# More split buffers for the first key units, an in-place post-mix normalisation, and separate output buffers in the final layernorm

A Trainium2 kernel in raw Bass, reviewed for correctness before it was run.

## The reference

~~~python
import numpy as np
import jax
import jax.numpy as jnp
def _softmax(x, axis=-1):
    return jax.nn.softmax(x, axis=axis)
def _gelu(x):
    return jax.nn.gelu(x, approximate=True)
def _silu(x):
    return jax.nn.silu(x)
def _sigmoid(x):
    return jax.nn.sigmoid(x)
def _layernorm(x, axis=-1, eps=1e-05):
    m = jnp.mean(x, axis=axis, keepdims=True)
    v = jnp.var(x, axis=axis, keepdims=True)
    return (x - m) / jnp.sqrt(v + eps)
def _scatter_add(tgt, idx, src, axis=0):
    return tgt.at[idx].add(src)
def _segment_sum(src, seg, n):
    return jax.ops.segment_sum(src, seg, n)
kernel_name = 'mk_decoder_postln_d1_seqx_r4_80d229'
def setup_inputs(seed: int=0):
    np.random.seed(seed)
    _w = jnp.asarray
    def _rec_inputs():
        import jax
        import jax.numpy as jnp
        _rk = jax.random.key(seed)
        x = -0.0002928 + 1 * jax.random.normal(jax.random.fold_in(_rk, 1), (8, 512, 256), jnp.float32)
        _lenS = 512 - jax.random.randint(jax.random.fold_in(_rk, 7), (8,), 0, max(1, 512 // 4) + 1, jnp.int32)
        _lenS2 = 1601 - jax.random.randint(jax.random.fold_in(_rk, 8), (8,), 0, max(1, 1601 // 4) + 1, jnp.int32)
        _ctx_1024P = jax.random.normal(jax.random.fold_in(_rk, 11), (8, 16, 256), jnp.float32)
        _ctx_1024c = jax.random.dirichlet(jax.random.fold_in(_rk, 511), 0.3 * jnp.ones((16,), jnp.float32), (8, 1601))
        _ctx_1024t = jnp.einsum('bsk,bkd->bsd', _ctx_1024c, _ctx_1024P)
        _ctx_1024t = _ctx_1024t * jax.lax.rsqrt(jnp.mean(jnp.square(_ctx_1024t)) + 1e-12) * 0.953939
        ctx_1024 = -1.39393e-06 + 0.999914 * (_ctx_1024t + 0.3 * jax.random.normal(jax.random.fold_in(_rk, 611), (8, 1601, 256), jnp.float32))
        return (x, ctx_1024)
    x, ctx_1024 = _rec_inputs()
    def _L0_attn_setup():
        import jax, jax.numpy as jnp
        import numpy as np
        import math
        B, L, D, MAXL = (4, 1024, 256, 4096)
        def _shift1(a):
            return jnp.concatenate([jnp.zeros_like(a[:, :1]), a[:, :-1]], axis=1)
        key = jax.random.key(seed)
        ks = jax.random.split(key, 12)
        s = 0.02
        def w(k, shape):
            return jax.random.normal(k, shape, jnp.float32) * s
        return {'x': jax.random.normal(ks[0], (B, L, D), jnp.float32), 'pos_phases': jax.random.normal(ks[1], (MAXL, D), jnp.float32) * math.pi, 'Wpv': w(ks[2], (D, D)), 'bpv': jnp.zeros((D,), jnp.float32), 'Wk': w(ks[3], (D, D)), 'bk': jnp.zeros((D,), jnp.float32), 'Wkv': w(ks[4], (D, D)), 'bkv': jnp.zeros((D,), jnp.float32), 'Wg1': w(ks[5], (2 * D, D)), 'bg1': jnp.zeros((D,), jnp.float32), 'Wg2': w(ks[6], (D, 1)), 'bg2': jnp.zeros((1,), jnp.float32), 'Wb1': w(ks[7], (D, D // 2)), 'bb1': jnp.zeros((D // 2,), jnp.float32), 'Wb2': w(ks[8], (D // 2, 2)), 'bb2': jnp.zeros((2,), jnp.float32), 'ln_g': jnp.ones((D,), jnp.float32), 'ln_b': jnp.zeros((D,), jnp.float32), 'Wo': w(ks[9], (D, D)), 'bo': jnp.zeros((D,), jnp.float32)}
    _L0_attn_all = _L0_attn_setup()
    _L0_attn_in = {k: v for k, v in _L0_attn_all.items() if k in ('pos_phases', 'Wpv', 'bpv', 'Wk', 'bk', 'Wkv', 'bkv', 'Wg1', 'bg1', 'Wg2', 'bg2', 'Wb1', 'bb1', 'Wb2', 'bb2', 'ln_g', 'ln_b', 'Wo', 'bo')}
    del _L0_attn_all
    def _L0_xattn_setup():
        import jax, jax.numpy as jnp
        import numpy as np
        import math
        D_MODEL = 256
        N_HEADS = 16
        D_HEAD = D_MODEL // N_HEADS
        key = jax.random.key(seed)
        ks = jax.random.split(key, 11)
        N, L, S = (2, 512, 512)
        inp = {'queries': jax.random.normal(ks[0], (N, L, D_MODEL), dtype=jnp.float32), 'keys': jax.random.normal(ks[1], (N, S, D_MODEL), dtype=jnp.float32), 'values': jax.random.normal(ks[2], (N, S, D_MODEL), dtype=jnp.float32), 'Wq': jax.random.normal(ks[3], (D_MODEL, N_HEADS * D_HEAD), dtype=jnp.float32) / math.sqrt(D_MODEL), 'bq': jnp.zeros((N_HEADS * D_HEAD,), dtype=jnp.float32), 'Wk': jax.random.normal(ks[4], (D_MODEL, N_HEADS * D_HEAD), dtype=jnp.float32) / math.sqrt(D_MODEL), 'bk': jnp.zeros((N_HEADS * D_HEAD,), dtype=jnp.float32), 'Wv': jax.random.normal(ks[5], (D_MODEL, N_HEADS * D_HEAD), dtype=jnp.float32) / math.sqrt(D_MODEL), 'bv': jnp.zeros((N_HEADS * D_HEAD,), dtype=jnp.float32), 'Wo': jax.random.normal(ks[6], (N_HEADS * D_HEAD, D_MODEL), dtype=jnp.float32) / math.sqrt(N_HEADS * D_HEAD), 'bo': jnp.zeros((D_MODEL,), dtype=jnp.float32)}
        return inp
    _L0_xattn_all = _L0_xattn_setup()
    _L0_xattn_in = {k: v for k, v in _L0_xattn_all.items() if k in ('Wq', 'bq', 'Wk', 'bk', 'Wv', 'bv', 'Wo', 'bo')}
    del _L0_xattn_all
    def _L0_ffn_setup():
        import jax, jax.numpy as jnp
        import numpy as np
        NEG_INF = jnp.float32(-1000000000.0)
        def _router(x, Wr, br, top_k=2):
            logits = jnp.einsum('bsd,de->bse', x, Wr) + br
            _, top_idx = jax.lax.top_k(logits, top_k)
            num_experts = logits.shape[-1]
            mask = jnp.any(top_idx[..., None] == jnp.arange(num_experts), axis=-2)
            sparse_logits = jnp.where(mask, logits, NEG_INF)
            weights = jax.nn.softmax(sparse_logits, axis=-1)
            return (weights, top_idx, mask)
        key = jax.random.key(seed)
        ks = jax.random.split(key, 8)
        B, S, D, E, H = (4, 512, 256, 8, 1024)
        sd = 1.0 / np.sqrt(D)
        sh = 1.0 / np.sqrt(H)
        x = jax.random.normal(ks[0], (B, S, D), dtype=jnp.float32)
        Wr = jax.random.normal(ks[1], (D, E), dtype=jnp.float32) * sd
        br = jnp.zeros((E,), dtype=jnp.float32)
        W1 = jax.random.normal(ks[2], (E, D, H), dtype=jnp.float32) * sd
        b1 = jnp.zeros((E, H), dtype=jnp.float32)
        W2 = jax.random.normal(ks[3], (E, H, D), dtype=jnp.float32) * sh
        b2 = jnp.zeros((E, D), dtype=jnp.float32)
        return {'x': x, 'Wr': Wr, 'br': br, 'W1': W1, 'b1': b1, 'W2': W2, 'b2': b2}
    _L0_ffn_all = _L0_ffn_setup()
    _L0_ffn_in = {k: v for k, v in _L0_ffn_all.items() if k in ('Wr', 'br', 'W1', 'b1', 'W2', 'b2')}
    del _L0_ffn_all
    return {'x': x, 'ctx_1024': ctx_1024, 'L0_attn_pos_phases': _L0_attn_in['pos_phases'], 'L0_attn_Wpv': _L0_attn_in['Wpv'], 'L0_attn_bpv': _L0_attn_in['bpv'], 'L0_attn_Wk': _L0_attn_in['Wk'], 'L0_attn_bk': _L0_attn_in['bk'], 'L0_attn_Wkv': _L0_attn_in['Wkv'], 'L0_attn_bkv': _L0_attn_in['bkv'], 'L0_attn_Wg1': _L0_attn_in['Wg1'], 'L0_attn_bg1': _L0_attn_in['bg1'], 'L0_attn_Wg2': _L0_attn_in['Wg2'], 'L0_attn_bg2': _L0_attn_in['bg2'], 'L0_attn_Wb1': _L0_attn_in['Wb1'], 'L0_attn_bb1': _L0_attn_in['bb1'], 'L0_attn_Wb2': _L0_attn_in['Wb2'], 'L0_attn_bb2': _L0_attn_in['bb2'], 'L0_attn_ln_g': _L0_attn_in['ln_g'], 'L0_attn_ln_b': _L0_attn_in['ln_b'], 'L0_attn_Wo': _L0_attn_in['Wo'], 'L0_attn_bo': _L0_attn_in['bo'], 'L0_xattn_Wq': _L0_xattn_in['Wq'], 'L0_xattn_bq': _L0_xattn_in['bq'], 'L0_xattn_Wk': _L0_xattn_in['Wk'], 'L0_xattn_bk': _L0_xattn_in['bk'], 'L0_xattn_Wv': _L0_xattn_in['Wv'], 'L0_xattn_bv': _L0_xattn_in['bv'], 'L0_xattn_Wo': _L0_xattn_in['Wo'], 'L0_xattn_bo': _L0_xattn_in['bo'], 'L0_ffn_Wr': _L0_ffn_in['Wr'], 'L0_ffn_br': _L0_ffn_in['br'], 'L0_ffn_W1': _L0_ffn_in['W1'], 'L0_ffn_b1': _L0_ffn_in['b1'], 'L0_ffn_W2': _L0_ffn_in['W2'], 'L0_ffn_b2': _L0_ffn_in['b2']}
def reference(x, ctx_1024, L0_attn_pos_phases, L0_attn_Wpv, L0_attn_bpv, L0_attn_Wk, L0_attn_bk, L0_attn_Wkv, L0_attn_bkv, L0_attn_Wg1, L0_attn_bg1, L0_attn_Wg2, L0_attn_bg2, L0_attn_Wb1, L0_attn_bb1, L0_attn_Wb2, L0_attn_bb2, L0_attn_ln_g, L0_attn_ln_b, L0_attn_Wo, L0_attn_bo, L0_xattn_Wq, L0_xattn_bq, L0_xattn_Wk, L0_xattn_bk, L0_xattn_Wv, L0_xattn_bv, L0_xattn_Wo, L0_xattn_bo, L0_ffn_Wr, L0_ffn_br, L0_ffn_W1, L0_ffn_b1, L0_ffn_W2, L0_ffn_b2):
    import jax
    import jax.numpy as jnp
    def _L0_attn_ref(x, pos_phases, Wpv, bpv, Wk, bk, Wkv, bkv, Wg1, bg1, Wg2, bg2, Wb1, bb1, Wb2, bb2, ln_g, ln_b, Wo, bo):
        import jax, jax.numpy as jnp
        import numpy as np
        import math
        B, L, D, MAXL = (4, 1024, 256, 4096)
        def _shift1(a):
            return jnp.concatenate([jnp.zeros_like(a[:, :1]), a[:, :-1]], axis=1)
        Bq, Lq, Dq = x.shape
        sqrtD = jnp.sqrt(jnp.float32(Dq))
        pp = pos_phases[:Lq]
        pos_cos, pos_sin = (jnp.cos(pp), jnp.sin(pp))
        pos_values = x @ Wpv + bpv
        pos_mem_cos = jnp.cumsum(pos_cos * pos_values, axis=1)
        pos_mem_sin = jnp.cumsum(pos_sin * pos_values, axis=1)
        pos_ret = (pos_cos * pos_mem_cos + pos_sin * pos_mem_sin) / sqrtD
        key_ph = jnp.tanh(x @ Wk + bk) * jnp.pi
        key_cos, key_sin = (jnp.cos(key_ph), jnp.sin(key_ph))
        kv_values = x @ Wkv + bkv
        x_shifted = _shift1(x)
        gate_in = jnp.concatenate([x, x_shifted], axis=-1)
        gh = jax.nn.gelu(gate_in @ Wg1 + bg1, approximate=False)
        value_gates = jax.nn.sigmoid(gh @ Wg2 + bg2)
        kc_s = _shift1(key_cos)
        ks_s = _shift1(key_sin)
        kv_mem_cos = jnp.cumsum(kc_s * kv_values * value_gates, axis=1)
        kv_mem_sin = jnp.cumsum(ks_s * kv_values * value_gates, axis=1)
        gate_cumsum = jnp.maximum(jnp.cumsum(value_gates, axis=1), 1.0)
        kv_ret = (key_cos * kv_mem_cos + key_sin * kv_mem_sin) / (jnp.sqrt(gate_cumsum) * sqrtD)
        bh = jax.nn.gelu(x @ Wb1 + bb1, approximate=False)
        bw = jax.nn.softmax(bh @ Wb2 + bb2, axis=-1)
        blended = bw[..., 0:1] * pos_ret + bw[..., 1:2] * kv_ret
        mu = jnp.mean(blended, axis=-1, keepdims=True)
        var = jnp.var(blended, axis=-1, keepdims=True)
        ln = (blended - mu) / jnp.sqrt(var + 1e-05) * ln_g + ln_b
        return x + ln @ Wo + bo
    def _L0_xattn_ref(queries, keys, values, Wq, bq, Wk, bk, Wv, bv, Wo, bo):
        import jax, jax.numpy as jnp
        import numpy as np
        import math
        D_MODEL = 256
        N_HEADS = 16
        D_HEAD = D_MODEL // N_HEADS
        N, L, _ = queries.shape
        S = keys.shape[1]
        H, D = (N_HEADS, D_HEAD)
        q = (queries @ Wq + bq).reshape(N, L, H, D)
        k = (keys @ Wk + bk).reshape(N, S, H, D)
        v = (values @ Wv + bv).reshape(N, S, H, D)
        sm = jnp.einsum('nlhd,nshd->nlhs', q, k) / math.sqrt(D)
        sm = jax.nn.softmax(sm, axis=1)
        attn = jnp.einsum('nlhs,nshd->nlhd', sm, v).reshape(N, L, H * D)
        return attn @ Wo + bo
    def _L0_ffn_ref(x, Wr, br, W1, b1, W2, b2):
        import jax, jax.numpy as jnp
        import numpy as np
        NEG_INF = jnp.float32(-1000000000.0)
        def _router(x, Wr, br, top_k=2):
            logits = jnp.einsum('bsd,de->bse', x, Wr) + br
            _, top_idx = jax.lax.top_k(logits, top_k)
            num_experts = logits.shape[-1]
            mask = jnp.any(top_idx[..., None] == jnp.arange(num_experts), axis=-2)
            sparse_logits = jnp.where(mask, logits, NEG_INF)
            weights = jax.nn.softmax(sparse_logits, axis=-1)
            return (weights, top_idx, mask)
        weights, top_idx, mask = _router(x, Wr, br, top_k=2)
        num_experts = W1.shape[0]
        out = jnp.zeros_like(x)
        for e in range(num_experts):
            h = jax.nn.relu(jnp.einsum('bsd,dh->bsh', x, W1[e]) + b1[e])
            y = jnp.einsum('bsh,hd->bsd', h, W2[e]) + b2[e]
            w = weights[:, :, e] * mask[:, :, e].astype(x.dtype)
            out = out + y * w[:, :, None]
        return out
    x = _layernorm(x + _L0_attn_ref(x, L0_attn_pos_phases, L0_attn_Wpv, L0_attn_bpv, L0_attn_Wk, L0_attn_bk, L0_attn_Wkv, L0_attn_bkv, L0_attn_Wg1, L0_attn_bg1, L0_attn_Wg2, L0_attn_bg2, L0_attn_Wb1, L0_attn_bb1, L0_attn_Wb2, L0_attn_bb2, L0_attn_ln_g, L0_attn_ln_b, L0_attn_Wo, L0_attn_bo), axis=-1)
    x = _layernorm(x + _L0_xattn_ref(x, ctx_1024, ctx_1024, L0_xattn_Wq, L0_xattn_bq, L0_xattn_Wk, L0_xattn_bk, L0_xattn_Wv, L0_xattn_bv, L0_xattn_Wo, L0_xattn_bo), axis=-1)
    x = _layernorm(x + _L0_ffn_ref(x, L0_ffn_Wr, L0_ffn_br, L0_ffn_W1, L0_ffn_b1, L0_ffn_W2, L0_ffn_b2), axis=-1)
    return x
_drawn_inputs = setup_inputs
def setup_inputs(seed=0):
    import zlib
    import numpy as np
    out = dict(_drawn_inputs(seed))
    spreads = {'L0_attn_bpv': (0.0, 0.1),
     'L0_attn_bk': (0.0, 0.625),
     'L0_attn_bkv': (0.0, 0.1),
     'L0_attn_bg1': (0.0, 0.8),
     'L0_attn_bb1': (0.0, 0.8),
     'L0_attn_bb2': (0.0, 0.473),
     'L0_attn_ln_g': (1.0, 0.2),
     'L0_attn_ln_b': (0.0, 0.1),
     'L0_attn_bo': (0.0, 0.1),
     'L0_xattn_bq': (0.0, 0.8),
     'L0_xattn_bk': (0.0, 0.1),
     'L0_xattn_bv': (0.0, 0.1),
     'L0_xattn_bo': (0.0, 0.1),
     'L0_ffn_br': (0.0, 0.1),
     'L0_ffn_b1': (0.0, 0.1),
     'L0_ffn_b2': (0.0, 0.1)}
    factors = {'L0_attn_Wg1': 8.0, 'L0_attn_Wg2': 8.0, 'L0_attn_Wb1': 8.0, 'L0_attn_Wb2': 5.955}
    for name, (base, spread) in spreads.items():
        noise = np.random.default_rng([zlib.crc32(name.encode()), seed]).standard_normal(out[name].shape)
        drawn = base * np.exp(spread * noise) if base else spread * noise
        out[name] = jnp.asarray(drawn.astype(out[name].dtype))
    for name, factor in factors.items():
        out[name] = (out[name] * factor).astype(out[name].dtype)
    return out
~~~

## The kernel before

This version passed the check below.

Parts that the change does not touch are left out, as marked.

~~~python
import math
from contextlib import ExitStack
import concourse.bass as bass
from concourse import mybir
P = 128
F32 = mybir.dt.float32
BF16 = mybir.dt.bfloat16
U32 = mybir.dt.uint32
I32 = mybir.dt.int32
ALU = mybir.AluOpType
ACT = mybir.ActivationFunctionType
AX_X = mybir.AxisListType.X
class Steps:
    def __init__(self, before):
        self.before, self.n = before, 0
    def next(self):
        self.n += 1
        return self.before + self.n
def last_user(k, buffer_of):
    same = [p for p, buf in enumerate(buffer_of) if buf == buffer_of[k]]
    before = [p for p in same if p < k]
    return (0, before[-1]) if before else (-1, same[-1])
def decoder_layer(nc, a, out):
    B, L, D = a["x"].shape
    SU = a["ctxT"].shape[-1]
    S_REAL = a["S_REAL"]
    H = 16
    DH = D // H
    C = D // P
    TT = L // P
    E = a["W1"].shape[0]
    HID = a["W1"].shape[-1]
    HC = HID // P
    GH = 4
    G = H // GH
    NG = B * G
    ST = -(-S_REAL // P)
    TAIL = S_REAL - (ST - 1) * P
    UT = SU // P
    UNITS, FIRST_UNITS = 2 * B, 3
    KC = SU // 2
    PARTS = 3
    Q_SLOTS = (0, 0, 1, 1, 0, 2)
    K_SLOTS = (0, 1, 0, 1, 2, 0)
    STACK = DH * len(Q_SLOTS)
    PAD = 32
    TWO_PI = 2 * math.pi
    TWO_PI_HI = 6.28125
    ROUND = 1.5 * 2.0 ** 23
    PI_DOWN = 3.1415925
    EPS = 1e-5
    SCALE = 1.0 / math.sqrt(DH)
    ROOT_D = math.sqrt(D)
    assert C == 2 and TT == 4 and B % 2 == 0 and G == 4 and E == 8
    q_parts = nc.dram_tensor("q_parts", [PARTS, B, D, L], BF16, kind="Internal").ap()
    k_parts = nc.dram_tensor("k_parts", [PARTS, UNITS, D, SU], BF16, kind="Internal").ap()
    v_all = nc.dram_tensor("v_all", [UNITS, G, P, UT * GH * DH], F32, kind="Internal").ap()
    attn_all = nc.dram_tensor("attn_all", [NG, P, L], F32, kind="Internal").ap()
    ROW = D + 2
    AT_DEST, AT_WEIGHT = D, D + 1
    TOKENS = B * L
    REGION = TOKENS + P
    NO_DEST = 4 * TOKENS
    NO_TILE = E * REGION
    TILES = 2 * TOKENS // P + E
    xs = nc.dram_tensor("xs", [E * REGION + P, ROW], F32, kind="Internal").ap()
    y_all = nc.dram_tensor("y_all", [2 * TOKENS, D], F32, kind="Internal").ap()
    x2_all = nc.dram_tensor("x2_all", [B, L, D], F32, kind="Internal").ap()
    x1_all = nc.dram_tensor("x1_all", [B, L, D], F32, kind="Internal").ap()
    with ExitStack() as top:
        def sem(name):
            return top.enter_context(nc.semaphore(name))
        def tensors(ctx):
            def sb(name, shape, dt=F32):
                return ctx.enter_context(nc.sbuf_tensor(name, shape, dt))
            return sb
        psum = top.enter_context(nc.psum_tensor("psum", [P, 8, 512], F32))
# ... lines 78 to 99 left out
        BO, XBO, XBV, _ = range(4)
        consts_loaded = sem("consts_loaded")
        N_CONSTS = 0
# ... lines 103 to 116 left out
        OPEN = 1
# ... lines 118 to 120 left out
        OPEN = 1
# ... lines 122 to 128 left out
        with ExitStack() as ctx:
# ... lines 130 to 160 left out
            kv_w = sb("kv_w", [P, L])
            mem_c = sb("mem_c", [P, C, L])
            mem_s = sb("mem_s", [P, C, L])
            pos_ret = sb("pos_ret", [P, C, L])
            kvg = sb("kvg", [P, C, L])
            blended = sb("blended", [P, C, L])
            centred = sb("centred", [P, C, L])
            squares = turns
            var_ln = sb("var_ln", [P, L])
            rstd_b = sb("rstd_b", [P, L])
            normed = sb("normed", [P, C, L])
            ln_t = sb("ln_t", [P, C, L])
            y = sb("y", [P, TT, D])
            stats = sb("stats", [P, TT, 6])
            moments = sb("moments", [P, TT, 2])
            rstd_ln = sb("rstd_ln", [P, TT])
            rstd = sb("rstd", [P, TT])
            x1 = sb("x1", [P, TT, D])
            x1t = sb("x1t", [P, C, L])
            q_f = sb("q_f", [P, C, L])
# ... lines 181 to 189 left out
            (phase_ready, gate_h_ready, blend_h_ready, gate_t_ready, key_trig_ready, act_abs, bexp_ready,
             bsum_r_ready, gate_rs_ready, act_ln, squares_ready, rstd_b_ready, ln_ready, rstd_ready,
             x1t_copied, q_copied) = (sem(n) for n in (
                 "phase_ready", "gate_h_ready", "blend_h_ready", "gate_t_ready", "key_trig_ready",
                 "act_abs", "bexp_ready", "bsum_r_ready", "gate_rs_ready", "act_ln",
                 "squares_ready", "rstd_b_ready", "ln_ready", "rstd_ready", "x1t_copied", "q_copied"))
            (dve_pos, dve_mix, pv_used, below_max_ready, gate_sum_ready, bsum_ready, kv_used,
             blended_ready, centred_ready, normed_ready, moments_ready, x1_ready) = (
# ... lines 198 to 215 left out
                (own_row[:], a["own_row"]),
                (tile_no[:], a["tile_no"]),
                (wg1[:], a["Wg1"].rearrange("(c p) d -> p c d", p=P)),
                (wb1[:], a["Wb1"].rearrange("(c p) d -> p c d", p=P)),
                (pos[:], a["posT"].rearrange("(c p) l -> p c l", p=P)),
            ] + [(t[:], a[n].rearrange("(c p) d -> p c d", p=P)) for t, n in (
                (wpv, "Wpv"), (wk, "Wk"), (wkv, "Wkv"), (wo, "Wo"), (wq, "xWq"))]
            N_CONSTS = 16 * len(consts)
            ct = sb("ct", [P, 2, C, SU])
            K_BUFS = C
            k_f, k_rest = mem_c[:, :, 0:KC], mem_s[:, :, 0:KC]
            k_out = sb("k_out", [P, K_BUFS, PARTS, KC], BF16)
            v_out = sb("v_out", [P, G, UT, GH * DH])
            xw_loaded, neg_bk_ready, kp_ready, k_copied, k_hi, k_mid, k_rest_ready, k_split = (
                sem(n) for n in ("xw_loaded", "neg_bk_ready", "kp_ready", "k_copied", "k_hi", "k_mid",
                                 "k_rest_ready", "k_split"))
            ct_loaded = (sem("ct_loaded0"), sem("ct_loaded1"))
            k_stored = [sem(f"k_stored{i}") for i in range(K_BUFS)]
            v_stored = sem("v_stored")
            vp_ready, v_copied = sem("vp_ready"), sem("v_copied")
            KJ = 2 * C
            VJ = (UT + 1) // 2
# ... lines 238 to 245 left out
            def first_units_pe(pe):
                pe.wait_ge(xw_loaded, 32)
                for u in range(FIRST_UNITS):
                    it, h = divmod(u, 2)
                    pe.wait_ge(ct_loaded[h], 16 * (it + 1))
                    for j in range(KJ):
                        co, s0 = j // 2, (j % 2) * KC
                        for k in range(C):
                            last = pe.matmul(psum[:, j % 4, 0:KC], xwk[:, k, co * P:(co + 1) * P],
                                             ct[:, h, k, s0:s0 + KC], start=k == 0, stop=k == C - 1)
                        last.then_inc(kp_ready, 1)
                    for j in range(VJ):
# ... lines 258 to 265 left out
                    pe.wait_ge(k_copied, KJ * (u + 1))
                    pe.wait_ge(v_copied, VJ * (u + 2))
            def first_units_act(act):
                act.wait_ge(neg_bk_ready, 1)
                act.wait_ge(blended_ready, B)
                for u in range(FIRST_UNITS):
                    it, h = divmod(u, 2)
                    def middle(j):
                        act.wait_ge(k_rest_ready, KJ * u + j + 1)
                        act.activation(k_out[:, j % K_BUFS, 1], k_rest[:, j % K_BUFS], ACT.Copy) \
                            .then_inc(k_mid, 1)
                    for j in range(KJ):
                        kb = j % K_BUFS
                        act.wait_ge(k_split, KJ * u + j - K_BUFS + 1 + K_BUFS)
                        act.wait_ge(kp_ready, KJ * u + j + 1)
                        act.activation(k_f[:, kb], psum[:, j % 4, 0:KC], ACT.Identity,
                                       bias=neg_bk[:, j // 2:j // 2 + 1], scale=-SCALE).then_inc(k_copied, 1)
                        wait(act, k_stored[kb], 16 * (KJ // K_BUFS * u + j // K_BUFS))
                        act.wait_ge(k_copied, KJ * u + j + 1)
                        act.activation(k_out[:, kb, 0], k_f[:, kb], ACT.Copy).then_inc(k_hi, 1)
                        if j:
                            middle(j - 1)
                    middle(KJ - 1)
            def first_units_pool(pool):
                for u in range(FIRST_UNITS):
                    it, h = divmod(u, 2)
                    for j in range(KJ):
                        kb = j % K_BUFS
                        pool.wait_ge(k_mid, KJ * u + j + 1)
                        pool.tensor_tensor(k_out[:, kb, 2], k_rest[:, kb], k_out[:, kb, 1],
                                           ALU.subtract).then_inc(k_split, 1)
                        wait_alone(pool, (k_split, KJ * u + j + 1 + K_BUFS))
                        co, s0 = j // 2, (j % 2) * KC
                        pool.dma_start(
                            k_parts[:, u, co * P:(co + 1) * P, s0:s0 + KC].rearrange("n p s -> p n s"),
                            k_out[:, kb]).then_inc(k_stored[kb], 16)
                    wait_alone(pool, (v_copied, VJ * (u + 2)))
                    pool.dma_start(v_all[u].rearrange("g p f -> p g f"),
                                   v_out[:].rearrange("p g t f -> p g (t f)")).then_inc(v_stored, 16)
                for i in range(K_BUFS):
                    pool.wait_ge(k_stored[i], 16 * FIRST_UNITS * KJ // K_BUFS)
                pool.wait_ge(v_stored, 16 * FIRST_UNITS)
            def first_units_v(v):
                v.tensor_scalar(neg_bk[:], cols[:, XBK:XBK + C], -SCALE, None, ALU.mult).then_inc(neg_bk_ready, 1)
                v.sem_inc(v_copied, VJ)
                v.sem_inc(k_split, K_BUFS)
                for u in range(FIRST_UNITS):
                    it, h = divmod(u, 2)
                    for j in range(KJ):
                        v.wait_ge(k_hi, KJ * u + j + 1)
                        kb = j % K_BUFS
                        v.tensor_tensor(k_rest[:, kb], k_f[:, kb], k_out[:, kb, 0], ALU.subtract) \
                            .then_inc(k_rest_ready, 1)
                    wait(v, v_stored, 16 * u)
                    for j in range(VJ):
                        v.wait_ge(vp_ready, VJ * u + j + 1)
                        n = min(2, UT - 2 * j)
                        for i in range(n):
                            last = v.tensor_tensor(
                                v_out[:, :, 2 * j + i, :],
                                psum[:, 4 + j % 4, i * D:(i + 1) * D].rearrange("p (g f) -> p g f", g=G),
                                rows[:, XBV, :].rearrange("p (g f) -> p g f", g=G), ALU.add)
                        last.then_inc(v_copied, 1)
            DVE_FRONT, DVE_END = 29, 4
# ... lines 330 to 337 left out
            with nc.Block() as block:
# ... lines 339 to 356 left out
                def _(pool):
# ... lines 358 to 371 left out
                    def step(c, it, h, front, mid, end):
# ... lines 373 to 379 left out
                        if end:
                            e = c - 2
                            wait_alone(pool, (x1_ready, e + 1))
                            pool.dma_start(x1_all[e].rearrange("(t p) d -> p t d", p=P), x1[:]).then_inc(x1_stored, 16)
                            wait_alone(pool, (q_stored, 16 * PARTS * e), (q_copied, e + 1 + OPEN))
                            pool.tensor_scalar(q_out[:, 0], q_f[:], 1.0, None, ALU.mult).then_inc(pool_split, 1)
                            pool.wait_ge(pool_split, 3 * e + 1)
                            pool.tensor_tensor(q_rest[:], q_f[:], q_out[:, 0], ALU.subtract).then_inc(pool_split, 1)
                            wait_alone(pool, (pool_split, 3 * e + 2))
                            pool.tensor_scalar(q_out[:, 1], q_rest[:], 1.0, None, ALU.mult).then_inc(pool_split, 1)
                            pool.wait_ge(pool_split, 3 * e + 3)
                            pool.tensor_tensor(q_out[:, 2], q_rest[:], q_out[:, 1], ALU.subtract).then_inc(q_split, 1)
                            wait_alone(pool, (q_split, e + 1 + OPEN))
                            for part in range(PARTS):
                                pool.dma_start(q_parts[part, e].rearrange("(c p) l -> p c l", p=P),
# ... lines 395 to 401 left out
                def _(pe):
# ... lines 403 to 408 left out
                    def step(c, it, h, front, mid, end):
# ... lines 410 to 421 left out
                        if end:
                            if front:
                                pe.wait_ge(pv_used, b)
                            wait(pe, q_copied, e + OPEN)
                            pe.wait_ge(ln_ready, e + 1)
                            for t in range(TT):
                                for k in range(C):
# ... lines 429 to 473 left out
                    pipeline(pe, step)
                    pe.wait_ge(q_copied, B + OPEN)
                    pe.wait_ge(rstd_b_ready, B)
                    pe.wait_ge(x1_ready, B)
                    first_units_pe(pe)
                @block.scalar
                def _(act):
                    def step(c, it, h, front, mid, end):
# ... lines 482 to 521 left out
                        if mid:
                            wait(act, var_ready, m)
                            act.wait_ge(centred_ready, m + 1)
                            act.activation(squares[:], centred[:], ACT.Square).then_inc(squares_ready, 1)
                        if end:
                            wait(act, q_ready, e + OPEN)
                            act.wait_ge(x1t_ready, e + 1 + OPEN)
                            act.activation(x1t[:], psum[:, 5:7], ACT.Copy).then_inc(x1t_copied, 1)
                        if mid:
                            act.wait_ge(var_ready, m + 1)
# ... lines 532 to 541 left out
                        if mid:
                            wait(act, mix_out_ready, m)
                            act.wait_ge(normed_ready, m + 1)
                            for i in range(C):
                                last = act.activation(ln_t[:, i], normed[:, i], ACT.Identity, bias=col(LNB + i),
                                                      scale=col(LNG + i))
                            last.then_inc(ln_ready, 1)
                        if end:
                            wait(act, q_split, e + OPEN)
                            act.wait_ge(q_ready, e + 1 + OPEN)
                            for i in range(C):
                                last = act.activation(q_f[:, i], psum[:, 5 + i], ACT.Identity, bias=col(BQ + i))
# ... lines 554 to 563 left out
                def _(v):
                    v.wait_ge(consts_loaded, N_CONSTS)
                    v.tensor_tensor(mcols[:, 1:2], col(WB2), col(WB2 + 1), ALU.subtract).then_inc(dve_pos, 1)
                    v.tensor_tensor(mcols[:, 2:3], col(BW_A), col(BW_B), ALU.subtract)
                    v.tensor_scalar(mcols[:, 0:1], col(BG2), 0.5, None, ALU.mult)
# ... lines 569 to 585 left out
                    def step(c, it, h, front, mid, end):
# ... lines 587 to 624 left out
                        if front:
                            v.wait_ge(pv_ready, b + 1)
                            for i in range(C):
                                v.scalar_tensor_tensor(mem_c[:, i], psum[:, 5 + i], col(BPV + i), pos_cos[:, i], ALU.add,
                                                       ALU.mult).then_inc(dve_front, 1)
                                steps.next()
                            for i in range(C):
                                last = v.scalar_tensor_tensor(mem_s[:, i], psum[:, 5 + i], col(BPV + i), pos_sin[:, i],
                                                              ALU.add, ALU.mult)
                                last.then_inc(pv_used if i else dve_front, 1)
                            s_pos = steps.next()
                            wait(v, bexp_ready, b)
                            v.wait_ge(bw_z_ready, b + 1)
                            v.tensor_scalar(below_max[:, 0], psum[:, 4], mcols[:, 2:3], 0.0, ALU.add, ALU.min)
                            v.tensor_scalar(below_max[:, 1], psum[:, 4], mcols[:, 2:3], 0.0, ALU.add, ALU.max) \
                                .then_inc(below_max_ready, 1)
                        if mid:
                            v.wait_ge(blended_ready, m + 1)
                            wait(v, squares_ready, m)
                            v.wait_ge(mean_ready, m + 1)
                            for i in range(C):
                                last = v.tensor_tensor(centred[:, i], blended[:, i], psum[:, 7], ALU.subtract)
                            last.then_inc(centred_ready, 1)
                        if end:
                            wait(v, x1_stored, 16 * e)
                            wait(v, x1t_ready, e + OPEN)
                            v.wait_ge(moments_ready, e + 1)
                            v.wait_ge(rstd_ready, e + 1)
                            for t in range(TT):
                                last = v.tensor_scalar(x1[:, t], y[:, t], moments[:, t, 0:1], rstd[:, t:t + 1],
                                                       ALU.subtract, ALU.mult)
                            last.then_inc(x1_ready, 1)
                        if front:
                            v.wait_ge(dve_front, s_pos)
                            v.wait_ge(pv_used, b + 1)
                            scan(mem_c)
                            s = scan(mem_s)
                            v.wait_ge(bexp_ready, b + 1)
                            wait(v, bsum_r_ready, b)
                            v.tensor_tensor(bsum[:], bexp[:, 0], bexp[:, 1], ALU.add).then_inc(bsum_ready, 1)
                            v.wait_ge(dve_front, s - 2)
                            times(mem_c[:], mem_c[:], pos_cos[:])
                            v.wait_ge(dve_front, s)
                            s = times(mem_s[:], mem_s[:], pos_sin[:])
                            v.wait_ge(dve_front, s)
                            times(pos_ret[:], mem_c[:], mem_s[:], ALU.add)
                            v.wait_ge(kv_ready, b + 1)
                            for i in range(C):
                                v.scalar_tensor_tensor(kvg[:, i], psum[:, 2 + i], col(BKV + i), gate[:], ALU.add,
                                                       ALU.mult).then_inc(kv_used if i else dve_front, 1)
                            s = steps.next()
                            v.wait_ge(dve_front, s)
                            v.wait_ge(kv_used, b + 1)
                            v.wait_ge(key_trig_ready, b + 1)
                            times(mem_c[:], kvg[:], key_cos[:, :, 0:L])
                            s = times(mem_s[:], kvg[:], key_sin[:, :, 0:L])
                        if mid:
                            v.wait_ge(centred_ready, m + 1)
                            wait(v, ln_ready, m)
                            v.wait_ge(rstd_b_ready, m + 1)
                            for i in range(C):
                                last = v.tensor_tensor(normed[:, i], centred[:, i], rstd_b[:], ALU.mult)
                            last.then_inc(normed_ready, 1)
                        if front:
                            v.wait_ge(dve_front, s - 1)
                            scan(mem_c)
                            v.wait_ge(dve_front, s)
                            s = scan(mem_s)
                            v.wait_ge(dve_front, s - 2)
                            times(mem_c[:], mem_c[:], key_cos[:, :, 1:L + 1])
                            v.wait_ge(dve_front, s)
                            s = times(mem_s[:], mem_s[:], key_sin[:, :, 1:L + 1])
                            v.wait_ge(dve_front, s)
                            times(mem_c[:], mem_c[:], mem_s[:], ALU.add)
                            v.wait_ge(bsum_r_ready, b + 1)
                            v.wait_ge(gate_rs_ready, b + 1)
# ... lines 701 to 711 left out
                            v.wait_ge(dve_front, s)
                            v.tensor_tensor(blended[:], pos_ret[:], mem_c[:], ALU.add).then_inc(blended_ready, 1)
                            assert steps.n == DVE_FRONT, steps.n
                        if end:
# ... lines 716 to 718 left out
        with attention_scope as ctx:
            sb = tensors(ctx)
            SUBS = 2 * ST
            SCORE_BUFS, P_BUFS = 3, 6
            N_SUB, N_TILE = 2 * SUBS, 2 * ST
            LAG = 3
# ... lines 725 to 731 left out
            ITEMS = 8
            FILL_AT = [1 + 6 * p for p in range(4)]
            AHEAD = 2
            FILLED = UNITS - FIRST_UNITS
# ... lines 736 to 755 left out
            CREDIT = N_TILE
# ... lines 757 to 771 left out
            with nc.Block() as block:
                @block.sync
                def _(sp):
# ... lines 775 to 815 left out
                    for h in range(2):
                        sp.wait_ge(attn_stored[h], 16 * NG // 2 + OPEN)
                LOADS = 16 * (3 * len(Q_SLOTS) + 2)
                def rows_of(t):
# ... lines 820 to 878 left out
                def _(v):
# ... lines 880 to 902 left out
                    def tile_step(tile, it, fill):
# ... lines 904 to 918 left out
                        for h in range(2):
                            if tile == ST * (h + 1) + LAG - 1:
                                v.wait_ge(pv_done, N_TILE * it + ST * (h + 1) + CREDIT)
                                v.wait_ge(attn_stored[h], 16 * it + OPEN)
                                v.tensor_copy(attn[:, h], psum[:, 6]).then_inc(attn_copied, 1)
                    v.memset(v_scaled[:], 0.0).then_inc(pads_zeroed, 1)
# ... lines 925 to 927 left out
                def _(pool):
                    def unit_step(p, at, it):
# ... lines 930 to 933 left out
                        if at == 0:
                            wait_alone(pool, (k1_stored[kb], 16 * (2 * it + p // 2)), (items_read, ITEMS * it + 2 * p + 2))
                            pool.tensor_scalar(k1_out[:, kb, 0], k1_f[:], 1.0, None, ALU.mult).then_inc(unit_steps, 1)
                        elif at == 1:
                            pool.wait_ge(unit_steps, before + 2)
                            pool.tensor_tensor(k1_rest[:], k1_f[:], k1_out[:, kb, 0], ALU.subtract) \
                                .then_inc(unit_steps, 1)
                        elif at == 2:
                            wait_alone(pool, (unit_steps, before + 3))
                            pool.tensor_scalar(k1_out[:, kb, 1], k1_rest[:], 1.0, None, ALU.mult).then_inc(unit_steps, 1)
                        elif at == 3:
                            pool.wait_ge(unit_steps, before + 4)
# ... lines 946 to 948 left out
                            pool.dma_start(k_parts[:, u, co * P:(co + 1) * P, s0:s0 + KC].rearrange("n p s -> p n s"),
                                           k1_out[:, kb]).then_inc(k1_stored[kb], 16)
                        elif p == 3:
                            wait_alone(pool, (items_read, ITEMS * (it + 1) + 1))
                            pool.dma_start(v_all[u].rearrange("g p f -> p g f"),
                                           v1_out[:].rearrange("p g t f -> p g (t f)")).then_inc(v1_stored, 16)
                    STEPS_OF_PAIR = 4
# ... lines 956 to 1002 left out
        with ExitStack() as ctx:
# ... lines 1004 to 1053 left out
            NORM_STEPS, ROUTE_STEPS = 4, 24
# ... lines 1055 to 1066 left out
            with nc.Block() as block:
# ... lines 1068 to 1165 left out
                def _(act):
                    def step(c, it, h, front, back):
                        b, e, he = c, c - 1, 1 - h
                        if back:
                            wait(act, logits_z_ready, e)
                            act.wait_ge(x2t_ready, e + 1)
                            act.activation(x2t[:], psum[:, 2:4], ACT.Copy).then_inc(x2t_copied, 1)
                        if front:
                            act.wait_ge(moments2_ready, b + 1)
# ... lines 1175 to 1185 left out
                        if back:
                            wait(act, b2_ready, e)
                            act.wait_ge(wts_t_ready, e + 1)
                            act.activation(wts_t[:], psum[0:E, 5], ACT.Copy).then_inc(wts_t_copied, 1)
                            act.wait_ge(acc_ready, e + 1)
                            act.dma_start(x2_all[e].rearrange("(t p) d -> p t d", p=P), x2b[:]).then_inc(x2b_stored, 16)
# ... lines 1192 to 1194 left out
                def _(v):
                    def wide(t):
                        return t.rearrange("p t d -> p (t d)").rearrange("p (n f) -> p n f", n=2)
                    def step(c, it, h, front, back):
# ... lines 1199 to 1214 left out
                        if back:
# ... lines 1216 to 1224 left out
                            for t in range(TT):
                                v.max_index(top8_at[:, t], top8[:, t], logits[:, t]).then_inc(dve_route, 1)
                                s_at = steps.next()
                            v.tensor_tensor(gap[:], top8[:, :, 1], top8[:, :, 0], ALU.subtract).then_inc(gap_ready, 1)
                        if front:
                            wait(v, scattered[h], 16 * 2 * TT * it)
# ... lines 1231 to 1322 left out
        with ExitStack() as ctx:
# ... lines 1324 to 1337 left out
            with nc.Block() as block:
# ... lines 1339 to 1350 left out
                def _(pe):
# ... lines 1352 to 1359 left out
                    with pe.Fori(0, TILES // 2) as it:
                        for h in range(2):
# ... lines 1362 to 1372 left out
                            pe.wait_ge(w2_ready, n + 1)
                            pe.wait_ge(y_scaled, n + OPEN)
                            for c in range(HC):
                                pe.wait_ge(h_ready, HC * n + c + 1)
# ... lines 1377 to 1380 left out
                def _(act):
                    with act.Fori(0, TILES // 2) as it:
                        for h in range(2):
                            n = 2 * it + h
                            if h:
                                act.wait_ge(mm2_done, n - 1 + OPEN)
                            else:
                                act.wait_ge(mm2_done, n + OPEN)
                            for c in range(HC):
                                act.wait_ge(mm1_done, HC // 4 * n + c // 4 + 1 + OPEN)
                                act.activation(hid[:, h, c], psum[:, 2 + 2 * h + c // 4, (c % 4) * P:(c % 4 + 1) * P],
                                               ACT.Relu, bias=b1[:, h, c:c + 1]).then_inc(h_ready, 1)
                @block.gpsimd
                def _(pool):
                    with pool.Fori(0, TILES // 2) as it:
                        for h in range(2):
                            n = 2 * it + h
                            wait_alone(pool, (y_scaled, n + 2 + OPEN))
                            pool.indirect_dma_start(y_all, bass.IndirectOffsetOnAxis(dest[:, h, :], 0), y_out[:, h], None,
                                                    bounds_check=2 * TOKENS - 1, oob_is_err=False) \
# ... lines 1401 to 1404 left out
                def _(v):
# ... lines 1406 to 1423 left out
                    with v.Fori(0, TILES // 2) as it:
                        for h in range(2):
                            n = 2 * it + h
                            v.wait_ge(y_scattered[1 - h], 16 * (it + h))
                            v.wait_ge(mm1_done, HC // 4 * n + OPEN)
                            v.wait_ge(xs_t_ready, n + 2)
                            take_rows(1 - h)
                            v.wait_ge(mm2_done, n + OPEN)
                            weights(bass.ds(n + 1, 1), 1 - h)
                            v.wait_ge(y_scattered[h], 16 * it)
                            v.wait_ge(mm2_done, n + 1 + OPEN)
                            v.tensor_scalar(y_out[:, h], psum[:, 6 + h, 0:D], weight[:, h], None, ALU.mult) \
                                .then_inc(y_scaled, 1)
        with ExitStack() as ctx:
            sb = tensors(ctx)
            y_in = sb("y_in", [P, 2, 2, TT, D])
            x2_in = sb("x2_in", [P, 2, TT, D])
            y_pair = sb("y_pair", [P, TT, D])
            y3 = sb("y3", [P, 2, TT, D])
            stats3 = sb("stats3", [P, TT, 6])
            moments3 = sb("moments3", [P, 2, TT, 2])
            rstd3_ln = sb("rstd3_ln", [P, 2, TT])
            rstd3 = sb("rstd3", [P, 2, TT])
            y_loaded = (sem("y_loaded0"), sem("y_loaded1"))
            out_stored = (sem("out_stored0"), sem("out_stored1"))
            pair_ready, y3_ready, stats3_ready, moments3_ready, act_ln3, rstd3_ready, out_ready = (sem(n) for n in (
                "pair_ready", "y3_ready", "stats3_ready", "moments3_ready", "act_ln3", "rstd3_ready", "out_ready"))
            with nc.Block() as block:
                @block.sync
                def _(sp):
                    def load(b, h):
                        for i in range(2):
                            sp.dma_start(y_in[:, h, i],
                                         y_all.rearrange("(i b t p) d -> i b p t d", i=2, b=B, p=P)[i, b]) \
                                .then_inc(y_loaded[h], 16)
                        sp.dma_start(x2_in[:, h], x2_all[b].rearrange("(t p) d -> p t d", p=P)) \
                            .then_inc(y_loaded[h], 16)
                    def store(b, h):
                        sp.wait_ge(out_ready, b + 1)
                        sp.dma_start(out[b].rearrange("(t p) d -> p t d", p=P), y3[:, h]).then_inc(out_stored[h], 16)
                    opened(sp, *out_stored)
                    for h in range(2):
                        load(h, h)
                    with sp.Fori(1, B // 2) as it:
                        for h in range(2):
                            b = 2 * it + h
                            sp.wait_ge(pair_ready, b - 1 + OPEN)
                            sp.wait_ge(y3_ready, b - 1 + OPEN)
                            load(b, h)
                            store(b - 2, h)
                    for h in range(2):
                        store(B - 2 + h, h)
                    for h in range(2):
                        sp.wait_ge(out_stored[h], 16 * B // 2 + OPEN)
                @block.gpsimd
                def _(pool):
                    opened(pool, pair_ready)
                    with pool.Fori(0, B // 2) as it:
                        for h in range(2):
                            b = 2 * it + h
                            pool.wait_ge(y3_ready, b + OPEN)
                            pool.wait_ge(y_loaded[h], 48 * (it + 1))
                            pool.tensor_tensor(y_pair[:], y_in[:, h, 0], y_in[:, h, 1], ALU.add).then_inc(pair_ready, 1)
                @block.vector
                def _(v):
                    opened(v, y3_ready)
                    def sums(b, it, h):
                        if it is not None:
                            v.wait_ge(out_stored[h], 16 * it + OPEN)
                        v.wait_ge(pair_ready, b + 1 + OPEN)
                        v.tensor_tensor(y3[:, h], x2_in[:, h], y_pair[:], ALU.add).then_inc(y3_ready, 1)
                        wait_alone(v, (y3_ready, b + 1 + OPEN))
                        for t in range(TT):
                            last = v.bn_stats(stats3[:, t], y3[:, h, t])
                        last.then_inc(stats3_ready, 1)
                        wait_alone(v, (stats3_ready, b + 1))
                        for t in range(TT):
                            last = v.bn_aggr(moments3[:, h, t], stats3[:, t])
                        last.then_inc(moments3_ready, 1)
                    def norm(b, h):
                        v.wait_ge(moments3_ready, b + 1)
                        v.wait_ge(rstd3_ready, b + 1)
                        for t in range(TT):
                            last = v.tensor_scalar(y3[:, h, t], y3[:, h, t], moments3[:, h, t, 0:1],
                                                   rstd3[:, h, t:t + 1], ALU.subtract, ALU.mult)
                        last.then_inc(out_ready, 1)
                    sums(0, None, 0)
                    sums(1, None, 1)
                    norm(0, 0)
                    with v.Fori(1, B // 2) as it:
                        for h in range(2):
                            sums(2 * it + h, it, h)
                            norm(2 * it + h - 1, 1 - h)
                    norm(B - 1, 1)
                @block.scalar
                def _(act):
                    with act.Fori(0, B // 2) as it:
                        for h in range(2):
                            b = 2 * it + h
                            act.wait_ge(moments3_ready, b + 1)
                            act.activation(rstd3_ln[:, h], moments3[:, h, :, 1], ACT.Ln, bias=eps_col[:]).then_inc(act_ln3, 1)
                            act.wait_ge(act_ln3, b + 1)
                            act.activation(rstd3[:, h], rstd3_ln[:, h], ACT.Exp, scale=-0.5).then_inc(rstd3_ready, 1)
# ... lines 1527 to 1529 left out
def kernel(**inputs):
# ... lines 1531 to 1535 left out
    B, L, D = x.shape
    S = ctx.shape[1]
# ... lines 1538 to 1545 left out
    E, TT = w[f + "W1"].shape[0], L // P
    tokens = np.arange(B * L, dtype=np.float32).reshape(B * TT, P).T
    arrays = {
        "before": np.triu(np.ones((P, P), np.float32), 1),
        "dest_ids": np.stack([tokens, tokens + B * L], axis=1),
        "region_at": np.tile(np.arange(E, dtype=np.float32) * (B * L + P), (P, 1)),
# ... lines 1552 to 1569 left out
    a = {n[3:]: nc.dram_tensor(n, v.shape, mybir.dt.from_np(v.dtype), kind="ExternalInput").ap()
         for n, v in arrays.items()}
    a["S_REAL"] = S
    out = nc.dram_tensor("out", [B, L, D], F32, kind="ExternalOutput").ap()
# ... lines 1574 to 1577 left out
~~~

## The change

The first three key units get one buffer per job of a unit instead of two shared ones. The scratch for this comes from `mem_c`, `mem_s`, `pos_ret` and `kvg`, which are free once the attention front end is done, so ScalarE can run ahead of the Pool split and the stores. `normed` now shares the storage of `centred`, which offsets much of the larger `k_out`. In the final phase the normalised rows go to a new `x3`, so the sum and statistics of the next batch need not wait for the previous output store.

~~~diff
--- before.py
+++ after.py
@@ -167,9 +167,9 @@
             centred = sb("centred", [P, C, L])
             squares = turns
             var_ln = sb("var_ln", [P, L])
             rstd_b = sb("rstd_b", [P, L])
-            normed = sb("normed", [P, C, L])
+            normed = centred
             ln_t = sb("ln_t", [P, C, L])
             y = sb("y", [P, TT, D])
             stats = sb("stats", [P, TT, 6])
             moments = sb("moments", [P, TT, 2])
@@ -221,10 +221,11 @@
             ] + [(t[:], a[n].rearrange("(c p) d -> p c d", p=P)) for t, n in (
                 (wpv, "Wpv"), (wk, "Wk"), (wkv, "Wkv"), (wo, "Wo"), (wq, "xWq"))]
             N_CONSTS = 16 * len(consts)
             ct = sb("ct", [P, 2, C, SU])
-            K_BUFS = C
-            k_f, k_rest = mem_c[:, :, 0:KC], mem_s[:, :, 0:KC]
+            K_BUFS = 2 * C
+            k_f = [t[:, i, 0:KC] for t in (mem_c, mem_s) for i in range(C)]
+            k_rest = [t[:, i, 0:KC] for t in (pos_ret, kvg) for i in range(C)]
             k_out = sb("k_out", [P, K_BUFS, PARTS, KC], BF16)
             v_out = sb("v_out", [P, G, UT, GH * DH])
             xw_loaded, neg_bk_ready, kp_ready, k_copied, k_hi, k_mid, k_rest_ready, k_split = (
                 sem(n) for n in ("xw_loaded", "neg_bk_ready", "kp_ready", "k_copied", "k_hi", "k_mid",
@@ -271,19 +272,19 @@
                 for u in range(FIRST_UNITS):
                     it, h = divmod(u, 2)
                     def middle(j):
                         act.wait_ge(k_rest_ready, KJ * u + j + 1)
-                        act.activation(k_out[:, j % K_BUFS, 1], k_rest[:, j % K_BUFS], ACT.Copy) \
+                        act.activation(k_out[:, j % K_BUFS, 1], k_rest[j % K_BUFS], ACT.Copy) \
                             .then_inc(k_mid, 1)
                     for j in range(KJ):
                         kb = j % K_BUFS
                         act.wait_ge(k_split, KJ * u + j - K_BUFS + 1 + K_BUFS)
                         act.wait_ge(kp_ready, KJ * u + j + 1)
-                        act.activation(k_f[:, kb], psum[:, j % 4, 0:KC], ACT.Identity,
+                        act.activation(k_f[kb], psum[:, j % 4, 0:KC], ACT.Identity,
                                        bias=neg_bk[:, j // 2:j // 2 + 1], scale=-SCALE).then_inc(k_copied, 1)
                         wait(act, k_stored[kb], 16 * (KJ // K_BUFS * u + j // K_BUFS))
                         act.wait_ge(k_copied, KJ * u + j + 1)
-                        act.activation(k_out[:, kb, 0], k_f[:, kb], ACT.Copy).then_inc(k_hi, 1)
+                        act.activation(k_out[:, kb, 0], k_f[kb], ACT.Copy).then_inc(k_hi, 1)
                         if j:
                             middle(j - 1)
                     middle(KJ - 1)
             def first_units_pool(pool):
@@ -291,9 +292,9 @@
                     it, h = divmod(u, 2)
                     for j in range(KJ):
                         kb = j % K_BUFS
                         pool.wait_ge(k_mid, KJ * u + j + 1)
-                        pool.tensor_tensor(k_out[:, kb, 2], k_rest[:, kb], k_out[:, kb, 1],
+                        pool.tensor_tensor(k_out[:, kb, 2], k_rest[kb], k_out[:, kb, 1],
                                            ALU.subtract).then_inc(k_split, 1)
                         wait_alone(pool, (k_split, KJ * u + j + 1 + K_BUFS))
                         co, s0 = j // 2, (j % 2) * KC
                         pool.dma_start(
@@ -313,9 +314,9 @@
                     it, h = divmod(u, 2)
                     for j in range(KJ):
                         v.wait_ge(k_hi, KJ * u + j + 1)
                         kb = j % K_BUFS
-                        v.tensor_tensor(k_rest[:, kb], k_f[:, kb], k_out[:, kb, 0], ALU.subtract) \
+                        v.tensor_tensor(k_rest[kb], k_f[kb], k_out[:, kb, 0], ALU.subtract) \
                             .then_inc(k_rest_ready, 1)
                     wait(v, v_stored, 16 * u)
                     for j in range(VJ):
                         v.wait_ge(vp_ready, VJ * u + j + 1)
@@ -640,8 +641,9 @@
                                 .then_inc(below_max_ready, 1)
                         if mid:
                             v.wait_ge(blended_ready, m + 1)
                             wait(v, squares_ready, m)
+                            wait(v, ln_ready, m)
                             v.wait_ge(mean_ready, m + 1)
                             for i in range(C):
                                 last = v.tensor_tensor(centred[:, i], blended[:, i], psum[:, 7], ALU.subtract)
                             last.then_inc(centred_ready, 1)
@@ -679,9 +681,8 @@
                             times(mem_c[:], kvg[:], key_cos[:, :, 0:L])
                             s = times(mem_s[:], kvg[:], key_sin[:, :, 0:L])
                         if mid:
                             v.wait_ge(centred_ready, m + 1)
-                            wait(v, ln_ready, m)
                             v.wait_ge(rstd_b_ready, m + 1)
                             for i in range(C):
                                 last = v.tensor_tensor(normed[:, i], centred[:, i], rstd_b[:], ALU.mult)
                             last.then_inc(normed_ready, 1)
@@ -1439,8 +1440,9 @@
             y_in = sb("y_in", [P, 2, 2, TT, D])
             x2_in = sb("x2_in", [P, 2, TT, D])
             y_pair = sb("y_pair", [P, TT, D])
             y3 = sb("y3", [P, 2, TT, D])
+            x3 = sb("x3", [P, 2, TT, D])
             stats3 = sb("stats3", [P, TT, 6])
             moments3 = sb("moments3", [P, 2, TT, 2])
             rstd3_ln = sb("rstd3_ln", [P, 2, TT])
             rstd3 = sb("rstd3", [P, 2, TT])
@@ -1459,9 +1461,9 @@
                         sp.dma_start(x2_in[:, h], x2_all[b].rearrange("(t p) d -> p t d", p=P)) \
                             .then_inc(y_loaded[h], 16)
                     def store(b, h):
                         sp.wait_ge(out_ready, b + 1)
-                        sp.dma_start(out[b].rearrange("(t p) d -> p t d", p=P), y3[:, h]).then_inc(out_stored[h], 16)
+                        sp.dma_start(out[b].rearrange("(t p) d -> p t d", p=P), x3[:, h]).then_inc(out_stored[h], 16)
                     opened(sp, *out_stored)
                     for h in range(2):
                         load(h, h)
                     with sp.Fori(1, B // 2) as it:
@@ -1488,9 +1490,9 @@
                 def _(v):
                     opened(v, y3_ready)
                     def sums(b, it, h):
                         if it is not None:
-                            v.wait_ge(out_stored[h], 16 * it + OPEN)
+                            v.wait_ge(out_ready, b - 1)
                         v.wait_ge(pair_ready, b + 1 + OPEN)
                         v.tensor_tensor(y3[:, h], x2_in[:, h], y_pair[:], ALU.add).then_inc(y3_ready, 1)
                         wait_alone(v, (y3_ready, b + 1 + OPEN))
                         for t in range(TT):
@@ -1499,23 +1501,24 @@
                         wait_alone(v, (stats3_ready, b + 1))
                         for t in range(TT):
                             last = v.bn_aggr(moments3[:, h, t], stats3[:, t])
                         last.then_inc(moments3_ready, 1)
-                    def norm(b, h):
+                    def norm(b, it, h):
+                        v.wait_ge(out_stored[h], 16 * it + OPEN)
                         v.wait_ge(moments3_ready, b + 1)
                         v.wait_ge(rstd3_ready, b + 1)
                         for t in range(TT):
-                            last = v.tensor_scalar(y3[:, h, t], y3[:, h, t], moments3[:, h, t, 0:1],
+                            last = v.tensor_scalar(x3[:, h, t], y3[:, h, t], moments3[:, h, t, 0:1],
                                                    rstd3[:, h, t:t + 1], ALU.subtract, ALU.mult)
                         last.then_inc(out_ready, 1)
                     sums(0, None, 0)
                     sums(1, None, 1)
-                    norm(0, 0)
+                    norm(0, 0, 0)
                     with v.Fori(1, B // 2) as it:
                         for h in range(2):
                             sums(2 * it + h, it, h)
-                            norm(2 * it + h - 1, 1 - h)
-                    norm(B - 1, 1)
+                            norm(2 * it + h - 1, it - 1 + h, 1 - h)
+                    norm(B - 1, B // 2 - 1, 1)
                 @block.scalar
                 def _(act):
                     with act.Fori(0, B // 2) as it:
                         for h in range(2):
~~~

## The check

The check is the build for the chip, then a run in the instruction-level simulator with its race detector on. The run must end, and the outputs must be finite and agree with the reference within bounds. The ways it can end:

A. it passes
B. a data race: two accesses to the same memory (SBUF, PSUM or DRAM) that nothing orders, a PSUM bank conflict among them
C. a semaphore race: a wait that different increments can meet, or an increment or clear that is not ordered with a wait and can change what the wait sees
D. deadlock or hang: instructions wait on each other for ever, whether the build finds the cycle, the simulator stops, or the run times out
E. NaN or inf turns up in an output or on the way
F. wrong values: finite, but they differ from the reference by more than the check allows
G. a read of memory that was never written or still holds another tile's data, or an access out of bounds
H. the build refuses the kernel: no space, an operand or instruction that the hardware rules do not allow, or a check of the builder such as low-precision accumulation
I. the chip stops the program with an error

## The review, before the run

**`normed = centred`.** VectorE writes `centred`, ScalarE reads it for `squares`, then VectorE multiplies it in place.
- The multiply waits `rstd_b_ready, m + 1`. ScalarE produces that after its own Square in program order and after `var_ready, m + 1`, which is the variance of those squares. The Square is therefore finished before the overwrite.
- ScalarE then reads the buffer for `ln_t`. The next `centred` write now follows `wait(v, ln_ready, m)` as well as `squares_ready, m`. Both readers of the previous trip are covered.
- Moving that wait earlier adds no cycle. ScalarE raises `ln_ready` to m in its previous step, which needs VectorE and TensorE only up to that step. `wait` is used as before for m = 0.

**First units, aliasing.** With S = 1601, SU = 896, so KC = 448 fits inside L = 512. KJ = 4 and K_BUFS = 4, so kb = j.
- `k_f` now also covers `mem_s`, written by ScalarE. It first passes `act.wait_ge(blended_ready, B)`. VectorE signals that on an instruction that follows the last `mem_s` read, with a `dve_front` wait between the two.
- `k_rest` covers `pos_ret` and `kvg`. In the lines shown, only VectorE touches these, and it writes `k_rest` only after `k_hi`, which also lies behind `blended_ready`.

**First units, counts.**
- `k_split` opens at 4 through `v.sem_inc(k_split, K_BUFS)`. ScalarE waits for 4u + j + 1, so in unit 1, job 0 it needs 5, which is split (0,0). This frees `k_f[kb]` and `k_rest[kb]`.
- The Pool wait is 4u + j + 5, its own split just made.
- `k_stored[kb]` gets 16 per unit. ScalarE waits for 16·(1·u + 0) before rewriting `k_out[:, kb, 0]`. Plane 1 follows on ScalarE, and plane 2 follows through `k_mid`.
- The final Pool wait is 16·3·4//4 = 48, which equals three stores.
- Each store semaphore has at most one DMA in flight, because the next split of that slot lies behind the ScalarE wait.
- From Pool, ScalarE in unit u + 1 needs only splits and stores of unit u, so these waits close no cycle. TensorE still protects its PSUM banks with `k_copied` and `v_copied`.

**Final phase.** VectorE runs sums 0, sums 1, norm 0, sums 2, norm 1, and so on.
- `sums(b)` rewrites `y3[:, h]` and `moments3[:, h]`. It waits `out_ready, b - 1`, which is norm(b-2). That norm waited for `rstd3_ready`, so the ScalarE reads of the old moments are also over. The stores no longer read `y3`.
- `norm` writes `x3[:, h]` after `out_stored[h]`. Inside the loop, h = 0 normalises batch 2it-1 in half 1 and waits 16(it-1)+1, after it-1 earlier stores. h = 1 normalises batch 2it in half 0 and waits 16it+1, after it earlier stores.
- With B = 8, the last `norm(7, 3, 1)` waits for 49, one opening plus the stores of 1, 3 and 5. The last SP wait is 65, four stores plus the opening.
- SP issues store(b-2) after load(b). norm(2) needs store(0), which needs only norm(0). sums(3) needs load(3), which sits behind the issue of store(0). No cycle appears through norm(7).
- `load` still waits on `pair_ready` and `y3_ready`, so `y_in` and `x2_in` are safe.

**Shapes and numerics.** Each `k_f[kb]` and `k_rest[kb]` is [P, 448], matching the `k_out` planes. All of `x3` that is stored has been written. No arithmetic changes.

**Least trust: space.** `k_out` grows from 5376 to 10752 bytes per partition while dropping `normed` returns 4096, a net 1280 bytes in a crowded scope. The Trainium skill's SBUF page leaves about 208 KiB usable per partition, and the full allocation list is not shown. Two more semaphores are also taken. `x3` costs 8192 bytes in a small scope of its own. A use of `K_BUFS`, or an alias of `pos_ret` or `kvg`, in lines left out would also matter. The later `unit_step` hard-codes `2 * it + p // 2`, which suggests its own two slots.

Chances: A 82%, B 5%, C 1%, D 3%, E 0.5%, F 1.5%, G 1%, H 5.5%, I 0.5%.

Forecast: A

## The result

The version passed the check.

## Why

The pass shows that the check found no missing ordering in the changed areas. The printed lines account for most of it.

**`normed = centred`.** One storage now has two writers on VectorE and two readers on ScalarE.
- The first reader is `act.activation(squares[:], centred[:], ACT.Square)`. The in-place multiply waits `v.wait_ge(rstd_b_ready, m + 1)`. ScalarE makes that value after `act.wait_ge(var_ready, m + 1)`, later in its order than the Square.
- The second reader is the `ln_t` activation. The moved `wait(v, ln_ready, m)` now stands before the next write of `centred`. Had it stayed before the multiply, no printed VectorE wait ahead of the subtraction of trip m would have named the `ln_t` activation of trip m-1. Whether an omitted step, such as the one that makes `y` for trip m-1, orders the two anyway cannot be read here. That slip is not run.
- The earlier wait closes no cycle, since the run ended.

**First units, counts.** KJ = 4 and K_BUFS = 4, so job j has slot j.
- `v.sem_inc(k_split, K_BUFS)` opens the semaphore at 4. The ScalarE wait is 4u + j + 1, so unit 1, job 0 needs 5, the split of unit 0, job 0. That split lies behind every read of `k_f[0]` and `k_rest[0]`.
- ScalarE waits for 16u on `k_stored[kb]`, and Pool ends on 16·3·4//4 = 48, three stores per slot.
- The ScalarE wait on `k_stored[kb]` uses `KJ // K_BUFS`. A K_BUFS of 8 would make `KJ // K_BUFS` zero, and no store would be waited for before its slot is reused. Not run.

**First units, aliases.** `k_f` lies on `mem_c` and `mem_s`, `k_rest` on `pos_ret` and `kvg`. ScalarE passes `act.wait_ge(blended_ready, B)` before its first job. The instruction that signals it is the last printed reader of `pos_ret` and `mem_c`, and it stands after the reads of `mem_s` and `kvg`. VectorE writes `k_rest` only after `k_hi`, which lies behind the same wait.

**Final phase.** `sums(b)` rewrites `y3[:, h]` and `moments3[:, h]` after `v.wait_ge(out_ready, b - 1)`, which is norm(b-2). The same wait lies behind the later ScalarE rewrite of `rstd3[:, h]`, through `moments3_ready`.

The store now guards `x3`. Batch b must wait for b // 2 earlier stores in its half, that is 16·(b // 2) + 1:

| batch | wait |
|---|---|
| 0, 1 | 1 |
| 2, 3 | 17 |
| 4, 5 | 33 |
| 6, 7 | 49 |

The loop gives these through `it - 1 + h`, and the last call through `B // 2 - 1`. With plain `it` in place of `it - 1 + h`, norm(1) would wait for 17 on `out_stored[1]`. The first store on that semaphore is store(1), and store(1) waits `out_ready` 2, which is norm(1) itself: a hang. A wait one store too low could let `norm` write `x3` while the earlier store of that half still reads it. Neither is run.

**Not settled by the printed lines.** The run shows that the allocations fit but not by how much. SU is not printed. Neither are the instruction that raises `rstd_b_ready` and the matmuls that read `squares` and `ln_t`, nor every use of `pos_ret` and `kvg`. No timing is shown, so whether the added buffers save time is open.

## On a chip

Nothing shown ran on a chip, so real store latencies against the new waits, and any gain in time, remain open. The Trainium skill's DMA page says only the full count of 16 means all data has landed and that two DMAs in flight on one semaphore can mislead a wait. By the code, each `k_stored[kb]` and `out_stored[h]` has at most one store in flight, so that hazard does not arise there.

## The review in hindsight

The forecast was right. Two steps decided it.
- The first was taking the reused `centred` as a buffer with two readers and checking each: "Both readers of the previous trip are covered."
- The second was putting numbers on the final phase, where "h = 0 normalises batch 2it-1 in half 1 and waits 16(it-1)+1" is the exact place an index slip could hang or race.

It put its largest doubt on space, where the omitted lines could not close it, and the build settled that.

Two small flaws remain. "With S = 1601, SU = 896" is stated as a fact, but SU comes from `a["ctxT"].shape[-1]`, whose value is not printed; the byte count of `k_out` and the net 1280 bytes rest on it. The fit into L = 512 did not need it, since `psum[:, j % 4, 0:KC]` already indexes a bank row of 512.

The review also closed `y3` and `moments3` but did not name `rstd3[:, h]`. ScalarE rewrites it for batch b while norm(b-2) is its last reader. The same `out_ready, b - 1` wait covers it, through `moments3_ready`.

## What to carry to other kernels

When two buffers are merged into one, list every reader of both. Check whether the wait that guarded the later write has to move ahead of the earlier write.
When an output gets its own buffer, split the old wait in two: the compute buffer waits for its last reader, and the new buffer waits for its store.
In a skewed loop, write out the store count for each batch, prologue and last call included, because one too many can hang and one too few can race.
When a slot count changes, recompute every opening, wait and final total that uses it.
